# A change to a kernel

A Trainium2 kernel in raw Bass. Each change is traced through the code before it is run; then its result is given, and at the end why.

## The inputs

From the reference program:

~~~python
kernel_name = 'mk_macaron_d1_jaxref_r4_6b8d65'
~~~

The reference program's inputs, by name, type and shape:

~~~text
L0_attn_x: float32 [2, 2048, 256]
L0_attn_wq: float32 [16, 256, 16]
L0_attn_bq: float32 [16, 1, 16]
L0_attn_wk: float32 [16, 256, 16]
L0_attn_bk: float32 [16, 1, 16]
L0_attn_wv: float32 [16, 256, 16]
L0_attn_bv: float32 [16, 1, 16]
L0_attn_wo: float32 [256, 256]
L0_attn_bo: float32 [256]
L0_ffn_k0: bool [512, 1024]
L0_ffn_k1: bool [1024, 1024]
L0_ffn_k2: bool [1024, 256]
L0_ffn_s0: float32 []
L0_ffn_s1: float32 []
L0_ffn_s2: float32 []
~~~

## The kernel

This version passes the check below. Parts that the changes do not touch are left out, as marked.

~~~python
from contextlib import ExitStack
from dataclasses import dataclass, replace
import concourse.bass as bass
from concourse import mybir
F32 = mybir.dt.float32
F16 = mybir.dt.float16
BF16 = mybir.dt.bfloat16
U8 = mybir.dt.uint8
I32 = mybir.dt.int32
ACT = mybir.ActivationFunctionType
ALU = mybir.AluOpType
AX = mybir.AxisListType
P = 128
BANK = 512
EPS = 1e-5
@dataclass
class Step:
    kind: str
    u: int = 0
    m: int = 0
    on_act: bool = True
    lo: int = 0
    hi: int = 0
    n: int = 0
    bank: int = 0
    mm: int = 0
    act: int = 0
    dve: int = 0
    hi_dve: int = 0
    free_act: int = 0
    free_dve: int = 0
    def last(self):
        return self.hi == self.n
FILLS = {
    "turn_x": (4, 0.75, (1, 1), (0, 2)),
    "turn_at": (4, 0.75, (1, 0), (0, 1)),
    "l1": (4, 1, (1, 1), (0, 2)),
    "l2": (16, 1, (1, 1), (0, 2)),
    "l3": (32, 0.5, (0, 1), (0, 1)),
    "qk": (2, 4, (1, 1), (0, 2)),
    "gqk": (2, 4, (1, 0), (1, 0)),
    "sq": (1, 1, (0, 1), (0, 1)),
    "v": (4, 2, (0, 2), (0, 2)),
    "out": (4, 2, (0, 1), (0, 1)),
    "range": (1, 1, (0, 3), (0, 3)),
}
class Numbers:
    def __init__(self):
        self.mm = self.act = self.dve = self.turn = 0
        self.held = [(0, 0)] * 8
    def lay(self, s, ring):
        n, _, helped, alone = FILLS[s.kind]
        s.lo, s.hi, s.n = 0, n, n
        s.bank = ring[self.turn % len(ring)]
        self.turn += 1
        s.free_act, s.free_dve = self.held[s.bank]
        add_act, add_dve = helped if s.on_act else alone
        self.mm, self.act, self.dve = self.mm + 1, self.act + add_act, self.dve + add_dve
        s.mm, s.act, s.dve, s.hi_dve = self.mm, self.act, self.dve, self.dve - 1
        self.held[s.bank] = (self.act if add_act else 0, self.dve if add_dve else 0)
def build(nc, x, wq, bq, wk, bk, wv, bv, wo_t, bo, k0, k1, k2, s0, s1, s2, out):
# ... lines 62 to 66 left out
    blocks = tokens // BANK
# ... lines 68 to 70 left out
    hpt = P // hd
    va = hd + 1
    key_tiles = seq // P
    qblocks = seq // BANK
    per_bank = BANK // dim
    assert qblocks == 4 and kd == 2 and hd == 16 and heads == 16 and batches == 2
    ACT0_SCALE = 64.0
    ACT1_SCALE = 1.0 / 16.0
    SAFE_SCORE = 60.0
    score_scale = float(hd) ** -0.5
    SAFE_NORMS = 0.98 * SAFE_SCORE * 2.0 / score_scale
    QK_SCALE = 1024.0
    RING = 5
    PROB_SLOTS = 6
    GROUP = 4
    BESIDE = 8.35
    groups = batches * qblocks * heads // GROUP
    group_steps = key_tiles // 2
    att_steps = groups * group_steps
    block_groups = heads // GROUP
    WHOLE = [0, 1, 2, 3, 5, 6, 7]
    SHARED = [5, 6, 7]
    O_BANK = 4
    def qkv(u):
        return [Step("qk", u, 0), Step("qk", u, 1), Step("qk", u, 2), Step("sq", u, 0), Step("qk", u, 3),
                Step("sq", u, 1), Step("v", u, 0), Step("sq", u, 2), Step("v", u, 1), Step("sq", u, 3)]
    def norm_turn(kind, u):
        return [Step("norm", u, kind), Step("xn", u, kind)]
    def turns(kind, u):
        return [Step(kind, u, k) for k in range(kd)]
    def from_attention(u):
        return ([Step("fetch", u, half) for half in range(kd)],
                [Step("heads", u, c) for c in range(kd * tpb)], [Step("out", u, m) for m in range(2)])
    def layers(u, ahead, behind):
        steps, divide, project = [], [], []
        after = behind is not None and behind < blocks
        if after:
            steps += norm_turn(1, behind)
        elif behind == blocks:
            steps.append(Step("peak"))
        if ahead is not None:
            if ahead >= blocks:
                fetch, divide, project = from_attention(ahead)
                steps += fetch
        early = after and behind % qblocks == qblocks - 1
        for m in range(kh):
            if m == 2 and ahead is not None and ahead < blocks:
                steps += norm_turn(0, ahead)
            if early and m == 3:
                steps += turns("turn_at", behind) + qkv(behind)
                if behind == qblocks - 1:
                    steps.append(Step("stage"))
            if project and m == kh - 2:
                steps += project + norm_turn(2, ahead)
            if m == kh - 2:
                if ahead is not None and not project:
                    steps += turns("turn_x", ahead)
                if after and not early:
                    steps += turns("turn_at", behind)
            steps.append(Step("l2", u, m))
            if m:
                steps += divide[2 * m - 2:2 * m]
        if project:
            steps += turns("turn_x", ahead)
        if ahead is not None:
            steps += [Step("l1", ahead, m) for m in range(kh)]
        if after and not early:
            steps += qkv(behind)
        if behind == blocks:
            steps.append(Step("range", blocks - 1))
        return steps + [Step("l3", u, t) for t in range(tpb // per_bank)] + [Step("load", u + RING - 1)]
    side = norm_turn(0, 0) + [Step("w0", 0, 0)] + turns("turn_x", 0) + [Step("w0", 0, 1), Step("w1")]
    side += [Step("l1", 0, m) for m in range(kh)]
    for u in range(2 * blocks):
        side += layers(u, u + 1 if u + 1 < 2 * blocks else None, u - 1 if 0 < u <= blocks + 1 else None)
    side = [s for s in side if s.kind != "load" or s.u < 2 * blocks]
    numbers = Numbers()
    work = []
    find = {}
    def lay(s, ring, on_act):
        s.on_act = on_act
        if s.kind in FILLS:
            numbers.lay(s, ring)
        find[s.kind, s.u, s.m] = s
        work.append(s)
    while not (side[0].kind == "l2" and side[0].u == qblocks + 1):
        lay(side.pop(0), WHOLE, True)
    scores_free = max(numbers.held[b][0] for b in range(4)), max(numbers.held[b][1] for b in range(4))
    credit = 0.0
    for n in range(att_steps):
        work.append(Step("att", n))
        credit += BESIDE
        while side and credit > 0:
            s = side[0]
            if s.kind == "fetch" and n < group_steps * (block_groups * (s.u - blocks) + 2 * (s.m + 1)):
                credit = 0.0
                break
            s.on_act = False
            if s.kind not in FILLS:
                lay(side.pop(0), SHARED, False)
                continue
            if not s.n:
                numbers.lay(s, SHARED)
                find[s.kind, s.u, s.m] = s
                s.hi = 0
            cost = FILLS[s.kind][1]
            lo = s.hi
            while s.hi < s.n and credit > 0:
                s.hi += 1
                credit -= cost
            work.append(replace(s, lo=lo))
            if s.hi == s.n:
                s.lo = 0
                side.pop(0)
        if n == group_steps * (groups // 2 - 1):
            assert ("v", blocks - 1, 1) in find
    work.append(Step("att_end"))
    tail_at = len(work)
    while side:
        lay(side.pop(0), WHOLE, True)
    done_fast = (numbers.mm, numbers.act, numbers.dve)
    again_a, again_b = len(work), 0
    redo = 2 * blocks
    for i in range(blocks):
        if i + 1 < RING:
            lay(Step("load", redo + i), WHOLE, True)
    for i in range(blocks):
        u = redo + i
        for s in norm_turn(1, u) + turns("turn_at", u) + [Step("gqk", u, n) for n in range(2 * kd)] + [
# ... lines 200 to 203 left out
    done_inputs = (numbers.mm, numbers.act, numbers.dve)
    redo_out = redo + blocks
    for i in range(blocks):
        u = redo_out + i
        fetch, divide, project = from_attention(u)
        for s in fetch + divide + project + norm_turn(2, u) + turns("turn_x", u) + [Step("l1", u, m) for m in range(kh)] + [
                Step("l2", u, m) for m in range(kh)] + [Step("l3", u, t) for t in range(tpb // per_bank)]:
            lay(s, WHOLE, True)
        if u + RING - 1 < redo_out + blocks:
            lay(Step("load", u + RING - 1), WHOLE, True)
    def block_of(u):
        return u % blocks
    norm_no, turned = {}, []
    for s in work:
        if s.kind == "norm":
            norm_no[s.u, s.m] = len(turned)
            turned.append(find["turn_at" if s.m == 1 else "turn_x", s.u, kd - 1].mm)
    stores, last_norm = {}, {}
    for s in work:
        if s.kind == "l3":
            stores[s.u] = 1
        if s.kind == "norm":
            last_norm[s.u] = norm_no[s.u, s.m]
    def stores_until(u):
        return 32 * sum(stores.get(v, 0) for v in range(u % RING, u + 1, RING))
    with ExitStack() as ctx:
        def sb(name, shape, dt):
            return ctx.enter_context(nc.sbuf_tensor(name, shape, dt))
        def sem(name):
            return ctx.enter_context(nc.semaphore(name))
        pe, dve, act, pool, sp = nc.tensor, nc.vector, nc.scalar, nc.gpsimd, nc.sync
        psum = ctx.enter_context(nc.psum_tensor("psum", [P, 8, BANK], F32))
        x_sb = sb("x_sb", [P, RING, tpb, dim], F32)
        v_sb = sb("v_sb", [P, tokens // P, heads, va], F32)
        w0 = sb("w0", [P, kd, hidden], F16)
        w1 = sb("w1", [P, kh, hidden], F16)
# ... lines 240 to 248 left out
        h0_hi = sb("h0_hi", [P, kh, BANK], F16)
        h0_lo = sb("h0_lo", [P, kh, BANK], F16)
# ... lines 251 to 253 left out
        q_st = sb("q_st", [P, 4, BANK], F16)
        k_st = sb("k_st", [P, 4, seq], F16)
        xn = sb("xn", [P, 2, tpb, dim], F32)
        xt_hi = sb("xt_hi", [P, kd, BANK], F16)
        xt_lo = sb("xt_lo", [P, kd, BANK], F16)
        at = sb("at", [P, kd, BANK], F32)
# ... lines 260 to 283 left out
        def internal(name, shape, dt):
            return nc.dram_tensor(name, shape, dt, kind="Internal").ap()
# ... lines 286 to 293 left out
        x0_in = [sem(f"x0_in{t}") for t in range(tpb)]
        k0_in = [sem(f"k0_in{k}") for k in range(kd)]
        scal_in, k1_in, k2_in, weights_in = (sem(n) for n in ("scal_in", "k1_in", "k2_in", "weights_in"))
        piece_out = [sem(f"piece_out{n}") for n in range(2 * kd)]
        staged = [sem(f"staged{n}") for n in range(2)]
        o_out = [sem(f"o_out{n}") for n in range(2)]
        att_in = [sem(f"att_in{n}") for n in range(kd)]
        consts, scal_done, table_seed, table_ready = (
            sem(n) for n in ("consts", "scal_done", "table_seed", "table_ready"))
        w0_done, w1_act, w1_dve, w2_done, qk_scaled = (
            sem(n) for n in ("w0_done", "w1_act", "w1_dve", "w2_done", "qk_scaled"))
        mm_done, act_done, dve_done = sem("mm_done"), sem("act_done"), sem("dve_done")
        ln, ln_x, squared, peaked, bo_added = (sem(n) for n in ("ln", "ln_x", "squared", "peaked", "bo_added"))
        qk_sem, exp_sem, pv_sem = sem("qk"), sem("exp"), sem("pv")
        o_copied, den_inv, att_ready = sem("o_copied"), sem("den_inv"), sem("att_ready")
        g_zero, g_in, g_pe, g_max, g_mout, g_mrow, g_exp, g_pv, g_o = (
            sem(n) for n in ("g_zero", "g_in", "g_pe", "g_max", "g_mout", "g_mrow", "g_exp", "g_pv", "g_o"))
        g_out = [sem(f"g_out{n}") for n in range(2)]
        CONSTS = 6
        IDENT = 3
        SCALARS = 10
        WEIGHTS_IN = 16 * 10
        LN_STEPS = 2 * tpb + 14
        STAGE = 16 * 2 * 2 * GROUP
        O_MOVE = 16 * 2 * GROUP
        O_ZEROED = 1
# ... lines 320 to 323 left out
        def wait_hi(engine, s):
            if s.on_act:
                engine.wait_ge(act_done, s.act)
            else:
                engine.wait_ge(dve_done, s.hi_dve)
        def x_loads(u):
            return u // RING + 1 - (u % RING == 0)
        def load_x(u):
            i = block_of(u)
            ts = slice(i * tpb, (i + 1) * tpb)
            sp.dma_start(x_sb[:, u % RING], (x_tiles if u < blocks else x1_tiles)[:, ts, :]).then_inc(x_in[u % RING], 16)
        def act_loads():
            for n, s in enumerate((s0, s1, s2)):
                act.dma_start(scal[:, n:n + 1], s.broadcast_to((P, 1))).then_inc(scal_in, 16)
            for k in range(kd):
                act.dma_start(k0_raw[:, k::kd, :], k0.rearrange("(h k p) n -> p k h n", p=P, k=kd)[:, k]
                              ).then_inc(k0_in[k], 16)
# ... lines 341 to 375 left out
        def pool_scalars():
            pool.wait_ge(scal_in, 16 * 3)
            pool.tensor_scalar(scal[:, 3:6], scal[:, 0:3], 0.0, None, ALU.is_lt).then_inc(scal_done, 1)
            pool.tensor_scalar(scal[:, 6:9], scal[:, 0:3], 0.0, None, ALU.is_gt).then_inc(scal_done, 1)
            pool.wait_ge(scal_done, 2)
            pool.tensor_tensor(scal[:, 6:9], scal[:, 6:9], scal[:, 3:6], ALU.subtract).then_inc(scal_done, 1)
            pool.wait_ge(scal_done, 3)
            w1_factor = ACT1_SCALE / ACT0_SCALE
            pool.tensor_scalar(scal[:, 12:13], scal[:, 6:7], 2.0 * ACT0_SCALE, None, ALU.mult).then_inc(scal_done, 1)
            pool.tensor_scalar(scal[:, 13:14], scal[:, 7:8], 2.0 * w1_factor, None, ALU.mult).then_inc(scal_done, 1)
            pool.tensor_scalar(scal[:, 14:15], scal[:, 7:8], -w1_factor, None, ALU.mult).then_inc(scal_done, 1)
            pool.tensor_tensor(scal[:, 9:12], scal[:, 0:3], scal[:, 6:9], ALU.mult).then_inc(scal_done, 1)
            pool.wait_ge(scal_done, 7)
# ... lines 389 to 394 left out
        def dve_w0(m):
            cols = slice(m * hidden // 2, (m + 1) * hidden // 2)
            for k in range(kd):
                dve.wait_ge(k0_in[k], 16)
                dve.tensor_tensor(w0[:, k, cols], k0_raw[:, k, cols], k0_raw[:, kd + k, cols], ALU.subtract
                                  ).then_inc(w0_done, 1)
        def dve_w1():
            dve.wait_ge(k1_in, 16)
            for k in range(1, kh, 2):
                dve.tensor_scalar(w1[:, k, :], k1_raw[:, k, :], scal[:, 13:14], scal[:, 14:15], ALU.mult, ALU.add
                                  ).then_inc(w1_dve, 1)
        def act_w1():
            act.wait_ge(k1_in, 16)
            act.wait_ge(scal_done, SCALARS)
            for k in range(0, kh, 2):
                act.activation(w1[:, k, :], k1_raw[:, k, :], ACT.Identity, scale=scal[:, 13:14], bias=scal[:, 14:15]
                               ).then_inc(w1_act, 1)
        def pe_steps(steps):
            for s in steps:
                if s.kind == "att":
                    pe_attention(s.u)
                elif s.kind == "att_end":
                    pe_values(att_steps - 1)
                    pe.wait_ge(exp_sem, 4 * att_steps)
                elif s.kind in FILLS:
                    pe_fill(s)
        def pe_fill(s):
            u, m, bank = s.u, s.m, s.bank
            if s.lo == 0:
                if s.free_act:
                    pe.wait_ge(act_done, s.free_act)
                if s.free_dve:
                    pe.wait_ge(dve_done, s.free_dve)
            for j in range(s.lo, s.hi):
                if s.kind in ("turn_x", "turn_at"):
                    n = norm_no[u, 1 if s.kind == "turn_at" else 0 if u < blocks else 2]
                    if j == 0 and m == 0:
                        pe.wait_ge(ln_x, tpb * (n + 1))
                        pe.wait_ge(consts, IDENT)
                    mm = pe.transpose(psum[:, bank, j * P:(j + 1) * P], xn[:, n % 2, j, m * P:(m + 1) * P], ident[:])
                elif s.kind == "l1":
                    half, k = divmod(j, kd)
                    if m == 0 and half == 0:
                        wait_hi(pe, find["turn_x", u, k])
                        if u == 0:
                            pe.wait_ge(w0_done, k + 1)
                    if u == 0 and m == kh // 2 and j < kd:
                        pe.wait_ge(w0_done, kd + k + 1)
                    if m == 0 and half == 1:
                        pe.wait_ge(dve_done, find["turn_x", u, k].dve)
                    mm = pe.matmul(psum[:, bank, :], w0[:, k, m * P:(m + 1) * P], (xt_hi, xt_lo)[half][:, k, :],
                                   start=(j == 0), stop=(j == s.n - 1))
                elif s.kind == "l2":
                    half, k = divmod(j, kh)
                    if m == 0 and half == 0:
                        wait_hi(pe, find["l1", u, k])
                        if u == 0 and k % 2 == 0:
                            pe.wait_ge(w1_act, k // 2 + 1)
                        if u == 0 and k % 2 == 1:
                            pe.wait_ge(w1_dve, k // 2 + 1)
                    if m == 0 and half == 1:
                        pe.wait_ge(dve_done, find["l1", u, k].dve)
                    mm = pe.matmul(psum[:, bank, :], w1[:, k, m * P:(m + 1) * P], (h0_hi, h0_lo)[half][:, k, :],
                                   start=(j == 0), stop=(j == s.n - 1))
                elif s.kind == "l3":
                    t, jj = divmod(j, 2 * kh)
                    half, k = divmod(jj, kh)
                    if m == 0 and t == 0 and half == 0:
                        wait_hi(pe, find["l2", u, k])
                        if u == 0:
                            pe.wait_ge(w2_done, 1)
                    if m == 0 and t == 0 and half == 1:
                        pe.wait_ge(dve_done, find["l2", u, k].dve)
                    tile = m * per_bank + t
                    mm = pe.matmul(psum[:, bank, t * dim:(t + 1) * dim], (h1_hi, h1_lo)[half][:, k, tile * P:(tile + 1) * P],
                                   w2[:, k, :], start=(jj == 0), stop=(jj == 2 * kh - 1))
                elif s.kind in ("qk", "gqk"):
                    if m == 0:
                        turn = find["turn_at", u, j]
                        if turn.on_act:
                            pe.wait_ge(act_done, turn.act)
                        else:
                            pe.wait_ge(dve_done, turn.dve)
# ... lines 478 to 481 left out
                elif s.kind == "sq":
                    pe.wait_ge(squared, 2 * kd * u + m + 1)
                    pe.wait_ge(consts, CONSTS)
                    mm = pe.matmul(psum[:, bank, :], head_ones[:], square[:, m % 2, :], start=True, stop=True)
# ... lines 486 to 490 left out
                    src, w = (at, wv_sb) if s.kind == "v" else (att_t, wo_sb)
                    mm = pe.matmul(psum[:, bank, t * dim:(t + 1) * dim], src[:, k, tile * P:(tile + 1) * P],
                                   w[:, k, :], start=(k == 0), stop=(k == kd - 1))
                elif s.kind == "range":
                    pe.wait_ge(peaked, 3)
                    mm = pe.transpose(psum[0:1, bank, 0:P], flag_f[:, kd:kd + 1], ident[:])
            if s.last():
                mm.then_inc(mm_done, 1)
        def out_no(u):
            return u - blocks if u < redo else u - redo_out + blocks
        def ready_after(u, m):
            return 2 * tpb * out_no(u) + tpb + per_bank * (m + 1)
        def pe_scores(n, tile):
            g, tp = divmod(n, group_steps)
            t = 2 * tp + tile
            for pair in range(2):
                e = 4 * n + 2 * tile + pair
                if e >= 2:
                    pe.wait_ge(exp_sem, e - 1)
                slot = g % 2 * 2 + pair
                for r in range(2):
                    rows = slice(64 * r, 64 * r + 64)
                    mm = pe.matmul(psum[:, 2 * pair + r, :], k_st[rows, slot, t * P:(t + 1) * P], q_st[rows, slot, :],
                                   start=True, stop=True)
                mm.then_inc(qk_sem, 1)
        def pe_values(n):
            g, tp = divmod(n, group_steps)
            b, g4 = g // (qblocks * block_groups), g % block_groups
            for tile in range(2):
                t = 2 * tp + tile
                if t == 0:
                    pe.wait_ge(o_copied, O_ZEROED + g)
                    pe.wait_ge(dve_done, find["v", (b + 1) * qblocks - 1, 1].dve)
                for j in range(GROUP):
                    e = 4 * n + 2 * tile + j // 2
                    if j % 2 == 0:
                        pe.wait_ge(exp_sem, e + 1)
                    mm = pe.matmul(psum[32 * j:32 * j + va, O_BANK, :], v_sb[:, b * key_tiles + t, GROUP * g4 + j, :],
                                   prob[:, e % PROB_SLOTS, j % 2, :], start=(t == 0), stop=(t == key_tiles - 1))
                mm.then_inc(pv_sem, 1)
        def pe_attention(n):
            if n == 0:
                pe.wait_ge(act_done, scores_free[0])
                pe.wait_ge(dve_done, scores_free[1])
            if n % group_steps == 0:
                g = n // group_steps
                pe.wait_ge(staged[g % 2], STAGE * (g // 2 + 1))
            pe_scores(n, 0)
            if n:
                pe_values(n - 1)
            pe_scores(n, 1)
        def act_steps(steps):
            for s in steps:
                u, m, bank = s.u, s.m, s.bank
                if s.kind == "att":
                    act_attention(s.u)
                elif s.kind == "w1":
                    act_w1()
                elif not s.on_act or s.kind not in FILLS or not s.last():
                    continue
                elif s.kind == "turn_x":
                    act.wait_ge(mm_done, s.mm)
                    act.activation(xt_hi[:, m, :], psum[:, bank, :], ACT.Copy).then_inc(act_done, 1)
                elif s.kind == "turn_at":
                    act.wait_ge(mm_done, s.mm)
                    act.activation(at[:, m, :], psum[:, bank, :], ACT.Copy).then_inc(act_done, 1)
                elif s.kind in ("l1", "l2"):
                    hi = (h0_hi if s.kind == "l1" else h1_hi)[:, m, :]
                    act.wait_ge(mm_done, s.mm)
                    act.activation(hi, psum[:, bank, :], ACT.Relu).then_inc(act_done, 1)
                elif s.kind == "qk":
                    act.wait_ge(qk_scaled, 4)
                    act.wait_ge(mm_done, s.mm)
                    if u:
                        act.wait_ge(piece_out[m], 16 * u)
                    bias = (bq_sb, bk_sb)[m % 2][:, m // 2:m // 2 + 1]
                    act.activation(piece[:, m, 0, :], psum[:, bank, :], ACT.Identity, bias=bias).then_inc(act_done, 1)
                elif s.kind == "gqk":
                    act.wait_ge(mm_done, s.mm)
                    if u > redo:
                        act.wait_ge(piece_out[m], 16 * (blocks + u - redo))
                    else:
                        act.wait_ge(piece_out[m], 16 * blocks)
                    bias = (bq_sb, bk_sb)[m % 2][:, m // 2:m // 2 + 1]
                    act.activation(g_piece(m), psum[:, bank, :], ACT.Identity, bias=bias).then_inc(act_done, 1)
        def act_attention(n):
            for tile in range(2):
                for pair in range(2):
                    e = 4 * n + 2 * tile + pair
                    act.wait_ge(qk_sem, e + 1)
                    if e >= PROB_SLOTS:
                        act.wait_ge(pv_sem, (e - PROB_SLOTS) // 2 + 1)
                    act.activation(prob[:, e % PROB_SLOTS], psum[:, 2 * pair:2 * pair + 2, :], ACT.Exp,
                                   scale=score_scale / QK_SCALE ** 2).then_inc(exp_sem, 1)
        def dve_steps(steps):
            for s in steps:
                u, m, bank = s.u, s.m, s.bank
                if s.kind == "att":
                    if s.u and s.u % group_steps == 0:
                        dve_o(s.u // group_steps - 1)
                elif s.kind == "att_end":
                    dve_o(groups - 1)
                elif s.kind == "norm":
                    dve_norm(s)
                elif s.kind == "xn":
                    dve_xn(s)
                elif s.kind == "heads":
                    dve_heads(s)
                elif s.kind == "peak":
                    dve_peak()
                elif s.kind == "w0":
                    dve_w0(m)
                elif s.kind == "w1":
                    dve_w1()
                elif s.kind not in FILLS or not s.last():
                    continue
                elif s.kind == "turn_x":
                    if s.on_act:
                        dve.wait_ge(act_done, s.act)
                    else:
                        dve.wait_ge(mm_done, s.mm)
                        dve.tensor_copy(xt_hi[:, m, :], psum[:, bank, :]).then_inc(dve_done, 1)
                        dve.wait_ge(dve_done, s.hi_dve)
                    dve.tensor_tensor(xt_lo[:, m, :], psum[:, bank, :], xt_hi[:, m, :], ALU.subtract).then_inc(dve_done, 1)
                elif s.kind == "turn_at":
                    if not s.on_act:
                        dve.wait_ge(mm_done, s.mm)
                        dve.tensor_copy(at[:, m, :], psum[:, bank, :]).then_inc(dve_done, 1)
                elif s.kind in ("l1", "l2"):
                    hi, lo = (h0_hi, h0_lo) if s.kind == "l1" else (h1_hi, h1_lo)
                    if s.on_act:
                        dve.wait_ge(act_done, s.act)
                    else:
                        dve.wait_ge(mm_done, s.mm)
                        dve.tensor_scalar(hi[:, m, :], psum[:, bank, :], 0.0, None, ALU.max).then_inc(dve_done, 1)
                        dve.wait_ge(dve_done, s.hi_dve)
                    dve.scalar_tensor_tensor(lo[:, m, :], psum[:, bank, :], 0.0, hi[:, m, :], ALU.max, ALU.subtract
                                             ).then_inc(dve_done, 1)
                elif s.kind == "l3":
                    xs = x_sb[:, u % RING, m * per_bank:(m + 1) * per_bank, :].rearrange("p a b -> p (a b)")
                    dve.wait_ge(mm_done, s.mm)
                    dve.scalar_tensor_tensor(xs, psum[:, bank, :], out_factor, xs, ALU.mult, ALU.add).then_inc(dve_done, 1)
                elif s.kind == "qk":
                    bias = (bq_sb, bk_sb)[m % 2][:, m // 2:m // 2 + 1]
                    dve.wait_ge(qk_scaled, 4)
                    if s.on_act:
                        dve.wait_ge(act_done, s.act)
                    else:
                        dve.wait_ge(mm_done, s.mm)
                        dve.wait_ge(piece_out[m], 16 * u)
                        dve.tensor_scalar(piece[:, m, 0, :], psum[:, bank, :], bias, None, ALU.add).then_inc(dve_done, 1)
                        dve.wait_ge(dve_done, s.hi_dve)
                    dve.scalar_tensor_tensor(piece[:, m, 1, :], psum[:, bank, :], bias, piece[:, m, 0, :],
                                             ALU.add, ALU.subtract).then_inc(dve_done, 1)
                elif s.kind == "sq":
                    dve.wait_ge(mm_done, s.mm)
                    dve.reduce_max(norms[:, m % 2, m // 2, u:u + 1], psum[:, bank, :], AX.X).then_inc(dve_done, 1)
                elif s.kind == "v":
                    dve.wait_ge(mm_done, s.mm)
                    for t in range(per_bank):
                        dve.tensor_tensor(v_sb[:, block_of(u) * tpb + m * per_bank + t, :, 0:hd],
                                          psum[:, bank, t * dim:(t + 1) * dim].rearrange("p (h e) -> p h e", e=hd),
                                          bv_sb[:].rearrange("p (h e) -> p h e", e=hd), ALU.add).then_inc(dve_done, 1)
                elif s.kind == "out":
                    xs = x_sb[:, u % RING, m * per_bank:(m + 1) * per_bank, :].rearrange("p a b -> p (a b)")
                    dve.wait_ge(bo_added, out_no(u) + 1)
                    dve.wait_ge(mm_done, s.mm)
                    dve.tensor_tensor(xs, psum[:, bank, :], xs, ALU.add).then_inc(dve_done, 1)
                elif s.kind == "range":
                    dve_range(s)
        def dve_norm(s):
            u, n = s.u, norm_no[s.u, s.m]
            m, base = moment[:, n % 2], LN_STEPS * n
            if s.m == 2:
                dve.wait_ge(dve_done, find["out", u, 1].dve)
            elif s.m == 1 and u < blocks:
                dve.wait_ge(dve_done, find["l3", u, 1].dve)
            elif u:
                dve.wait_ge(x_in[u % RING], 16 * x_loads(u))
            for t in range(tpb):
                if u == 0:
                    dve.wait_ge(x0_in[t], 16)
                dve.bn_stats(stats[:, t, :], x_sb[:, u % RING, t, :]).then_inc(ln, 1)
            dve.wait_ge(ln, base + tpb)
            for t in range(tpb):
                dve.bn_aggr(m[:, t, :], stats[:, t, :]).then_inc(ln, 1)
            dve.wait_ge(ln, base + 2 * tpb)
            var, minus_half, square_y, factor = (root[:, k, :] for k in range(4))
            dve.tensor_scalar(var, m[:, :, 1], EPS, None, ALU.add).then_inc(ln, 1)
            dve.wait_ge(ln, base + 2 * tpb + 1)
            dve.tensor_scalar(root_i[:, 0, :], var.bitcast(I32), 1, None, ALU.logical_shift_right).then_inc(ln, 1)
            dve.tensor_scalar(minus_half, var, -0.5, None, ALU.mult).then_inc(ln, 1)
            dve.wait_ge(ln, base + 2 * tpb + 3)
            dve.tensor_scalar(root_i[:, 1, :], root_i[:, 0, :], -1.0, float(0x5f3759df), ALU.mult, ALU.add).then_inc(ln, 1)
            y = root_i[:, 1, :].bitcast(F32)
            for k in range(3):
                at_k = base + 2 * tpb + 4 + 3 * k
                dve.wait_ge(ln, at_k)
                dve.tensor_tensor(square_y, y, y, ALU.mult).then_inc(ln, 1)
                if k == 2 and n == 0:
                    dve.wait_ge(scal_done, SCALARS)
                if k == 2:
                    dve.tensor_scalar(root[:, 5, :], y, 1.0 if s.m == 1 else scal[:, 12:13], None, ALU.mult
                                      ).then_inc(ln, 1)
                    y, at_k = root[:, 5, :], at_k + 1
                dve.wait_ge(ln, at_k + 1)
                dve.tensor_tensor(factor, square_y, minus_half, ALU.mult).then_inc(ln, 1)
                dve.wait_ge(ln, at_k + 2)
                to = rstd[:, n % 2, :] if k == 2 else root[:, 4, :] if k == 0 else root_i[:, 0, :].bitcast(F32)
                dve.scalar_tensor_tensor(to, factor, 1.5, y, ALU.add, ALU.mult).then_inc(ln, 1)
                y = to
        def dve_xn(s):
            u, n = s.u, norm_no[s.u, s.m]
            dve.wait_ge(ln, LN_STEPS * (n + 1))
            if n >= 2:
                dve.wait_ge(mm_done, turned[n - 2])
            for t in range(tpb):
                dve.tensor_scalar(xn[:, n % 2, t, :], x_sb[:, u % RING, t, :], moment[:, n % 2, t, 0:1],
                                  rstd[:, n % 2, t:t + 1], ALU.subtract, ALU.mult).then_inc(ln_x, 1)
        def dve_heads(s):
            half, c = divmod(s.m, tpb)
            no = out_no(s.u)
            cols = slice(c * P, (c + 1) * P)
            dve.wait_ge(att_in[half], 16 * 2 * (no + 1))
            dve.reciprocal(den_t[:, half, cols], den_t[:, half, cols]).then_inc(den_inv, 1)
            dve.wait_ge(den_inv, 2 * tpb * no + s.m + 1)
            dve.tensor_tensor(att_t[:, half, cols], att_t[:, half, cols], den_t[:, half, cols], ALU.mult
                              ).then_inc(att_ready, 1)
        def dve_o(g):
            dve.wait_ge(pv_sem, key_tiles * (g + 1))
            if g >= 2:
                dve.wait_ge(o_out[g % 2], O_MOVE * (g // 2))
            dve.tensor_copy(o_sb[:, g % 2, :], psum[:, O_BANK, :]).then_inc(o_copied, 1)
        def dve_peak():
            dve.wait_ge(dve_done, find["sq", blocks - 1, 2 * kd - 1].dve)
            dve.tensor_reduce(peak[:], norms[:], AX.X, ALU.max).then_inc(peaked, 1)
            dve.wait_ge(peaked, 1)
            dve.tensor_tensor(flag_f[:, 0:kd], peak[:, 0, :], peak[:, 1, :], ALU.add).then_inc(peaked, 1)
            dve.wait_ge(peaked, 2)
            dve.reduce_max(flag_f[:, kd:kd + 1], flag_f[:, 0:kd], AX.X).then_inc(peaked, 1)
        def dve_range(s):
            dve.wait_ge(mm_done, s.mm)
            dve.reduce_max(flag_f[0:1, 0:1], psum[0:1, s.bank, 0:P], AX.X).then_inc(dve_done, 1)
            dve.wait_ge(dve_done, s.dve - 2)
            dve.tensor_scalar(flag_f[0:1, 1:2], flag_f[0:1, 0:1], SAFE_NORMS * QK_SCALE ** 2, None, ALU.is_le
                              ).then_inc(dve_done, 1)
            dve.wait_ge(dve_done, s.dve - 1)
            dve.tensor_scalar(flag[:], flag_f[0:1, 1:2], -1.0, 1.0, ALU.mult, ALU.add).then_inc(dve_done, 1)
        def pool_steps(steps):
            for s in steps:
                u, m = s.u, s.m
                if s.kind == "qk" and s.last():
                    wait_hi(pool, s)
                    if 2 * kd * u + m >= 2:
                        v, k = (u, m - 2) if m >= 2 else (u - 1, m + 2)
                        pool.wait_ge(mm_done, find["sq", v, k].mm)
                    pool.tensor_tensor(square[:, m % 2, :], piece[:, m, 0, :], piece[:, m, 0, :], ALU.mult
                                       ).then_inc(squared, 1)
                elif s.kind == "out" and m == 0 and s.lo == 0:
                    pool.wait_ge(x_in[u % RING], 16 * x_loads(u))
                    pool.tensor_tensor(x_sb[:, u % RING], x_sb[:, u % RING],
                                       bo_sb[:].unsqueeze(1).broadcast_to((P, tpb, dim)), ALU.add).then_inc(bo_added, 1)
        def sp_steps(steps):
            for s in steps:
                u, m = s.u, s.m
                if s.kind == "att":
                    if s.u % group_steps == 0:
                        g = s.u // group_steps
                        if g + 1 < groups:
                            sp_stage(g + 1)
                        if g:
                            sp_o(g - 1)
                elif s.kind == "stage":
                    sp_stage(u)
                elif s.kind == "att_end":
                    sp_o(groups - 1)
                elif s.kind == "load":
                    sp_load(u)
                elif s.kind == "fetch":
                    sp_fetch(u, m)
                elif s.kind not in FILLS or not s.last():
                    continue
                elif s.kind == "qk":
                    sp.wait_ge(dve_done, s.dve)
                    dst = qk_dram[m % 2, :, m // 2 * P:(m // 2 + 1) * P, u * BANK:(u + 1) * BANK]
                    sp.dma_start(dst.rearrange("c p t -> p c t"), piece[:, m]).then_inc(piece_out[m], 16)
                elif s.kind == "gqk":
                    i = block_of(u)
                    sp.wait_ge(act_done, s.act)
                    sp.dma_start(gqk_dram[m % 2, m // 2 * P:(m // 2 + 1) * P, i * BANK:(i + 1) * BANK], g_piece(m)
                                 ).then_inc(piece_out[m], 16)
                elif s.kind == "l3":
                    ts = slice(block_of(u) * tpb + m * per_bank, block_of(u) * tpb + (m + 1) * per_bank)
                    sp.wait_ge(dve_done, s.dve)
                    sp.dma_start((x1_tiles if u < blocks else out_tiles)[:, ts, :],
                                 x_sb[:, u % RING, m * per_bank:(m + 1) * per_bank, :]).then_inc(x_out[u % RING], 16)
        def sp_load(u):
            old = u - RING
            if old >= 0:
                if stores_until(old):
                    sp.wait_ge(x_out[old % RING], stores_until(old))
                sp.wait_ge(ln_x, tpb * (last_norm[old] + 1))
            if u >= blocks:
                i = block_of(u)
                sp.wait_ge(x_out[i % RING], stores_until(i))
            load_x(u)
        def sp_stage(g):
            b, g4 = g // (qblocks * block_groups), g % block_groups
            qb = g // block_groups
            if g % (qblocks * block_groups) == 0:
                for n in range(2 * kd):
                    sp.wait_ge(piece_out[n], 16 * qblocks * (b + 1))
            if g >= 2:
                sp.wait_ge(qk_sem, 2 * key_tiles * (g - 1))
            keys = slice(b * seq, (b + 1) * seq)
            queries = slice(qb * BANK, (qb + 1) * BANK)
            for j in range(GROUP):
                slot, row = g % 2 * 2 + j // 2, 64 * (j % 2)
                hrows = slice((GROUP * g4 + j) * hd, (GROUP * g4 + j + 1) * hd)
                for c in range(2):
                    rows = slice(row + 2 * c * hd, row + 2 * (c + 1) * hd)
                    sp.dma_start(k_st[rows, slot, :], qk_dram[1, c:c + 1, hrows, keys].broadcast_to((2, hd, seq))
                                 ).then_inc(staged[g % 2], 16)
                    sp.dma_start(q_st[rows, slot, :], qk_dram[0, :, hrows, queries]).then_inc(staged[g % 2], 16)
        def sp_o(g):
            qb, g4 = divmod(g, block_groups)
            cols = slice(qb * BANK, (qb + 1) * BANK)
            sp.wait_ge(o_copied, O_ZEROED + g + 1)
            for j in range(GROUP):
                h = GROUP * g4 + j
                sp.dma_start(att_dram[h * hd:(h + 1) * hd, cols], o_sb[32 * j:32 * j + hd, g % 2, :]
                             ).then_inc(o_out[g % 2], 16)
                sp.dma_start(den_dram[h:h + 1, cols], o_sb[32 * j + hd:32 * j + va, g % 2, :]).then_inc(o_out[g % 2], 16)
        def sp_fetch(u, half):
            i, no = block_of(u), out_no(u)
            if u < redo:
# ... lines 827 to 848 left out
        G_IN = 16 * 2
        G_PE = key_tiles + 1 + key_tiles * qblocks
        G_MAX = key_tiles + 1
        def g_piece(m):
            return prob[:, m // 2, m % 2, :]
# ... lines 854 to 901 left out
        def pe_maxima_values(n, b, h, qb, t):
            e = (n * qblocks + qb) * key_tiles + t
            pe.wait_ge(g_exp, e + 1)
            if t == 0 and n * qblocks + qb >= 2:
                pe.wait_ge(g_o, n * qblocks + qb - 1)
            pe.matmul(psum[0:va, 4 + qb % 2, :], v_sb[:, b * key_tiles + t, h, :], gp[:, e % 4, :],
                      start=(t == 0), stop=(t == key_tiles - 1)).then_inc(g_pv, 1)
        def act_maxima():
            for n in range(len(all_heads)):
                for qb in range(qblocks):
                    for t in range(key_tiles):
                        e = (n * qblocks + qb) * key_tiles + t
                        act.wait_ge(g_pe, G_PE * n + key_tiles + 1 + qb * key_tiles + t + 1)
                        if e >= 4:
                            act.wait_ge(g_pv, e - 3)
                        act.activation(gp[:, e % 4, :], psum[:, t % 2, :], ACT.Exp,
                                       scale=score_scale / QK_SCALE ** 2).then_inc(g_exp, 1)
# ... lines 919 to 954 left out
        for engine in (pe, act, dve, pool, sp):
# ... lines 956 to 993 left out
def kernel(**inputs):
# ... lines 995 to 997 left out
    def features_first(w):
        return np.ascontiguousarray(np.asarray(w).transpose(1, 0, 2)).reshape(w.shape[1], -1)
# ... lines 1000 to 1011 left out
    args = [nc.dram_tensor(n, v.shape, mybir.dt.from_np(v.dtype), kind="ExternalInput").ap()
            for n, v in arrays.items()]
    shape = a["attn_x"].shape
    result = nc.dram_tensor("out_y", shape, F32, kind="ExternalOutput").ap()
# ... lines 1016 to 1019 left out
~~~

## The check

Each version is built for the chip and then run in the instruction-level simulator with its race detector on. The run must end, and the outputs must be finite and agree with the reference within bounds. A version can fail by a data race, a semaphore race, a deadlock, NaN or inf, wrong values, a read of memory that it has not written, or a refusal by the build. The simulator fills memory that was never written with NaN and refuses most reads of bytes that still belong to an earlier tile. The race detector takes semaphore waits and drains, with what follows from them, as order. Queue order serves between TensorE's matmuls and transposes, except in the row-tile case below; on another engine it does not order a compute instruction's write after an earlier compute instruction's read, whatever the distance. It also counts as data races, when nothing orders them, two engines on one PSUM bank and 32-partition quadrant, reads included; two matmuls from different row tiles of one tiling mode into one bank and quadrant; and two Pool instructions in which different Q7 cores both read or both write the same 16 partitions, the cores being counted from each operand's start partition. A wait on an engine's compute instruction covers its earlier compute instructions. Most reads of SBUF or PSUM bytes last written under another tensor's name are refused, padding included.

## Change 1, to the kernel above

~~~diff
--- before.py
+++ after.py
@@ -29,6 +29,7 @@
     hi_dve: int = 0
     free_act: int = 0
     free_dve: int = 0
+    mate: object = None
     def last(self):
         return self.hi == self.n
 FILLS = {
@@ -80,10 +81,10 @@
     score_scale = float(hd) ** -0.5
     SAFE_NORMS = 0.98 * SAFE_SCORE * 2.0 / score_scale
     QK_SCALE = 1024.0
-    RING = 5
-    PROB_SLOTS = 6
+    RING = 4
+    PROB_SLOTS = 8
     GROUP = 4
-    BESIDE = 8.35
+    BESIDE = 8.0
     groups = batches * qblocks * heads // GROUP
     group_steps = key_tiles // 2
     att_steps = groups * group_steps
@@ -116,7 +117,7 @@
         for m in range(kh):
             if m == 2 and ahead is not None and ahead < blocks:
                 steps += norm_turn(0, ahead)
-            if early and m == 3:
+            if early and m == (4 if ahead < blocks else 2):
                 steps += turns("turn_at", behind) + qkv(behind)
                 if behind == qblocks - 1:
                     steps.append(Step("stage"))
@@ -128,8 +129,8 @@
                 if after and not early:
                     steps += turns("turn_at", behind)
             steps.append(Step("l2", u, m))
-            if m:
-                steps += divide[2 * m - 2:2 * m]
+            if m in (1, 3):
+                steps += divide[2 * m - 2:2 * m + 2]
         if project:
             steps += turns("turn_x", ahead)
         if ahead is not None:
@@ -156,34 +157,81 @@
     while not (side[0].kind == "l2" and side[0].u == qblocks + 1):
         lay(side.pop(0), WHOLE, True)
     scores_free = max(numbers.held[b][0] for b in range(4)), max(numbers.held[b][1] for b in range(4))
+    def lay_idle(n):
+        while side and side[0].kind not in FILLS:
+            s = side[0]
+            if s.kind == "fetch" and n <= group_steps * (block_groups * (s.u - blocks) + 2 * (s.m + 1)):
+                break
+            lay(side.pop(0), SHARED, False)
+    def lay_pair(slots):
+        s, t = side[0], side[1]
+        if not s.n:
+            for half in (s, t):
+                half.on_act = False
+                numbers.lay(half, SHARED)
+                find[half.kind, half.u, half.m] = half
+            s.hi = 0
+        lo, s.hi = s.hi, s.hi + slots
+        work.append(replace(s, lo=lo, hi=s.hi, n=2 * s.n, mate=t))
+        if s.hi < 2 * s.n:
+            return False
+        s.lo, s.hi = 0, s.n
+        work.append(replace(t, lo=t.n, hi=t.n))
+        del side[0:2]
+        return True
+    def paired():
+        return side and side[0].kind in ("l1", "l2") and side[0].m % 2 == 0 and side[1].kind == side[0].kind
+    def lay_values(n):
+        work.append(Step("values", n))
+        if (n + 1) % group_steps == 0:
+            work.append(Step("o", n // group_steps))
     credit = 0.0
     for n in range(att_steps):
         work.append(Step("att", n))
-        credit += BESIDE
-        while side and credit > 0:
-            s = side[0]
-            if s.kind == "fetch" and n < group_steps * (block_groups * (s.u - blocks) + 2 * (s.m + 1)):
-                credit = 0.0
-                break
-            s.on_act = False
-            if s.kind not in FILLS:
-                lay(side.pop(0), SHARED, False)
-                continue
-            if not s.n:
-                numbers.lay(s, SHARED)
-                find[s.kind, s.u, s.m] = s
-                s.hi = 0
-            cost = FILLS[s.kind][1]
-            lo = s.hi
-            while s.hi < s.n and credit > 0:
-                s.hi += 1
-                credit -= cost
-            work.append(replace(s, lo=lo))
-            if s.hi == s.n:
-                s.lo = 0
-                side.pop(0)
+        work.append(Step("score", n, 0))
+        lay_idle(n)
+        if paired():
+            first = 5 if side[0].kind == "l2" else 4
+            lay_pair(first)
+            work.append(Step("score", n, 1))
+            lay_pair(8 - first)
+            work.append(Step("score", n, 2))
+            if n:
+                lay_values(n - 1)
+            credit = 0.0
+        else:
+            if n:
+                lay_values(n - 1)
+            work += [Step("score", n, 1), Step("score", n, 2)]
+            credit += BESIDE
+            while credit > 0 and side and side[0].kind in FILLS and (not paired() or side[0].lo < side[0].hi < side[0].n):
+                s = side[0]
+                if not s.n:
+                    s.on_act = False
+                    numbers.lay(s, SHARED)
+                    find[s.kind, s.u, s.m] = s
+                    s.hi = 0
+                cost = FILLS[s.kind][1]
+                lo = s.hi
+                while s.hi < s.n and credit > 0:
+                    s.hi += 1
+                    credit -= cost
+                work.append(replace(s, lo=lo))
+                if s.hi == s.n:
+                    s.lo = 0
+                    side.pop(0)
+                    lay_idle(n)
         if n == group_steps * (groups // 2 - 1):
             assert ("v", blocks - 1, 1) in find
+    work.append(Step("values", att_steps - 1))
+    work.append(Step("o", groups - 1))
+    if side[0].n and side[0].hi < side[0].n or side[0].kind == side[1].kind and side[1].n:
+        if side[1].n:
+            lay_pair(2 * side[0].n - side[0].hi)
+        else:
+            s = side.pop(0)
+            work.append(replace(s, lo=s.hi, hi=s.n))
+            s.lo, s.hi = 0, s.n
     work.append(Step("att_end"))
     tail_at = len(work)
     while side:
@@ -213,6 +261,7 @@
             lay(Step("load", u + RING - 1), WHOLE, True)
     def block_of(u):
         return u % blocks
+    pair_no = {mm: no + 1 for no, mm in enumerate(s.mm for s in work if s.mate and s.last())}
     norm_no, turned = {}, []
     for s in work:
         if s.kind == "norm":
@@ -303,7 +352,8 @@
         w0_done, w1_act, w1_dve, w2_done, qk_scaled = (
             sem(n) for n in ("w0_done", "w1_act", "w1_dve", "w2_done", "qk_scaled"))
         mm_done, act_done, dve_done = sem("mm_done"), sem("act_done"), sem("dve_done")
-        ln, ln_x, squared, peaked, bo_added = (sem(n) for n in ("ln", "ln_x", "squared", "peaked", "bo_added"))
+        ln, ln_x, squared, peaked, bo_added, halves = (
+            sem(n) for n in ("ln", "ln_x", "squared", "peaked", "bo_added", "halves"))
         qk_sem, exp_sem, pv_sem = sem("qk"), sem("exp"), sem("pv")
         o_copied, den_inv, att_ready = sem("o_copied"), sem("den_inv"), sem("att_ready")
         g_zero, g_in, g_pe, g_max, g_mout, g_mrow, g_exp, g_pv, g_o = (
@@ -413,10 +463,16 @@
             for s in steps:
                 if s.kind == "att":
                     pe_attention(s.u)
+                elif s.kind == "score":
+                    for tile, pair in (((0, 0), (0, 1)), ((1, 0),), ((1, 1),))[s.m]:
+                        pe_scores(s.u, tile, pair)
+                elif s.kind == "values":
+                    pe_values(s.u)
                 elif s.kind == "att_end":
-                    pe_values(att_steps - 1)
                     pe.wait_ge(exp_sem, 4 * att_steps)
-                elif s.kind in FILLS:
+                elif s.mate:
+                    pe_pair(s)
+                elif s.kind in FILLS and s.lo < s.hi:
                     pe_fill(s)
         def pe_fill(s):
             u, m, bank = s.u, s.m, s.bank
@@ -500,19 +556,48 @@
             return u - blocks if u < redo else u - redo_out + blocks
         def ready_after(u, m):
             return 2 * tpb * out_no(u) + tpb + per_bank * (m + 1)
-        def pe_scores(n, tile):
+        def pe_pair(s):
+            u, n = s.u, s.mate.n
+            if s.lo == 0:
+                for bank in (s, s.mate):
+                    if bank.free_act:
+                        pe.wait_ge(act_done, bank.free_act)
+                    if bank.free_dve:
+                        pe.wait_ge(dve_done, bank.free_dve)
+            for i in range(s.lo, s.hi):
+                turned, j = divmod(i, n)
+                half, k = divmod(j, n // 2)
+                if i == n:
+                    pe.wait_ge(halves, 2 * pair_no[s.mm])
+                if s.m == 0 and not turned:
+                    before = find["turn_x" if s.kind == "l1" else "l1", u, k]
+                    if half == 0:
+                        wait_hi(pe, before)
+                    else:
+                        pe.wait_ge(dve_done, before.dve)
+                w = (w0 if s.kind == "l1" else w1)[:, k, :]
+                a = ((xt_hi, xt_lo) if s.kind == "l1" else (h0_hi, h0_lo))[half][:, k, :]
+                for bank, first in ((s, 0), (s.mate, 1)):
+                    r = (first + turned) % 2
+                    rows = slice(64 * r, 64 * r + 64)
+                    mm = pe.matmul(psum[:, bank.bank, :], w[rows, bank.m * P:(bank.m + 1) * P], a[rows, :],
+                                   start=(i == 0), stop=(i == 2 * n - 1))
+                    if i == n - 1:
+                        mm.then_inc(halves, 1)
+                    if i == 2 * n - 1:
+                        mm.then_inc(mm_done, 1)
+        def pe_scores(n, tile, pair):
             g, tp = divmod(n, group_steps)
             t = 2 * tp + tile
-            for pair in range(2):
-                e = 4 * n + 2 * tile + pair
-                if e >= 2:
-                    pe.wait_ge(exp_sem, e - 1)
-                slot = g % 2 * 2 + pair
-                for r in range(2):
-                    rows = slice(64 * r, 64 * r + 64)
-                    mm = pe.matmul(psum[:, 2 * pair + r, :], k_st[rows, slot, t * P:(t + 1) * P], q_st[rows, slot, :],
-                                   start=True, stop=True)
-                mm.then_inc(qk_sem, 1)
+            e = 4 * n + 2 * tile + pair
+            if e >= 2:
+                pe.wait_ge(exp_sem, e - 1)
+            slot = g % 2 * 2 + pair
+            for r in range(2):
+                rows = slice(64 * r, 64 * r + 64)
+                mm = pe.matmul(psum[:, 2 * pair + r, :], k_st[rows, slot, t * P:(t + 1) * P], q_st[rows, slot, :],
+                               start=True, stop=True)
+            mm.then_inc(qk_sem, 1)
         def pe_values(n):
             g, tp = divmod(n, group_steps)
             b, g4 = g // (qblocks * block_groups), g % block_groups
@@ -535,10 +620,6 @@
             if n % group_steps == 0:
                 g = n // group_steps
                 pe.wait_ge(staged[g % 2], STAGE * (g // 2 + 1))
-            pe_scores(n, 0)
-            if n:
-                pe_values(n - 1)
-            pe_scores(n, 1)
         def act_steps(steps):
             for s in steps:
                 u, m, bank = s.u, s.m, s.bank
@@ -585,11 +666,8 @@
         def dve_steps(steps):
             for s in steps:
                 u, m, bank = s.u, s.m, s.bank
-                if s.kind == "att":
-                    if s.u and s.u % group_steps == 0:
-                        dve_o(s.u // group_steps - 1)
-                elif s.kind == "att_end":
-                    dve_o(groups - 1)
+                if s.kind == "o":
+                    dve_o(s.u)
                 elif s.kind == "norm":
                     dve_norm(s)
                 elif s.kind == "xn":
@@ -758,12 +836,10 @@
                         g = s.u // group_steps
                         if g + 1 < groups:
                             sp_stage(g + 1)
-                        if g:
-                            sp_o(g - 1)
+                elif s.kind == "o":
+                    sp_o(u)
                 elif s.kind == "stage":
                     sp_stage(u)
-                elif s.kind == "att_end":
-                    sp_o(groups - 1)
                 elif s.kind == "load":
                     sp_load(u)
                 elif s.kind == "fetch":
~~~

### Trace

1. Hunks in order:
 - `mate` field on `Step`.
 - `RING` 5→4 (x_sb, x_in, x_out), `PROB_SLOTS` 6→8 (prob), `BESIDE` 8.0.
 - `early` insertion moves from m==3 to m==4 or 2; `divide` goes in fours after m 1 and 3.
 - New scheduler: `lay_idle`, `lay_pair`, `paired`, `lay_values`; steps "score", "values", "o"; closing of a half-done fill.
 - `pair_no`; semaphore `halves`.
 - `pe_steps` dispatch; `pe_pair` (K=64 row tiles into two of banks 5, 6, 7); `pe_scores` by pair.
 - `dve_steps` and `sp_steps` run `dve_o` and `sp_o` on "o".

2. Sizes. blocks = 8, kh = 8, kd = 2, tpb = 4, group_steps = 8, groups = 32, att_steps = 256. x_sb loses 4·256·4 = 4096 bytes per partition. If prob is 2·512 two-byte elements per slot (declaration left out), it gains 2·2048 = 4096. On that assumption, no net growth.

3. Ring of 4. `load` u+3 comes at the end of layers(u); its old slot owner is u-1. `sp_load` waits for `stores_until(u-1)` and `ln_x` of `last_norm[u-1]`. For u-1 < 8 that norm is norm(1,u-1), at the start of layers(u); for larger u it is norm(2,u-1), earlier still. First trip: load 4 needs norm(1,0) in layers(1). Middle: load 8 in layers(5) needs x_out[0] ≥ 64 and norm(1,4). The count `x_loads(8)` = 8//4+1-1 = 2 matches loads 4 and 8. Redo: u=16 gives 4, matching loads 4, 8, 12, 16; three initial redo loads follow `i + 1 < RING`. The startup loads in `sp_loads` are left out. The visible arithmetic closes.

4. prob with 8 slots. ACT at e waits `pv_sem ≥ (e-8)//2+1`, the count that finishes the tile of e-8, the slot's previous user. At e = 4n+3 this is 2n-2, reached by values(n-2). In the paired branch values(n-1) comes after all scores of n, so ACT needs nothing later than values(n-2). No cycle, and no early overwrite.

5. Scores. The waits remain `exp_sem ≥ e-1`, clearing banks 2·pair and 2·pair+1 from e-2. `qk_sem` still gets 4 per step and 32 per group, so `sp_stage(g)` with 2·16·(g-1) holds. The final PE wait, 4·256, is still reached, because all exps are driven by "att".

6. Pair bookkeeping. Can an odd m lead, or another step split a pair? Insertions occur before m = 2, 4, 6 or after m = 1, 3, so every even l2 has its odd partner next; the l1 steps are consecutive. l2: 2·16 = 32 slots advance 5, 8, 13, 16, ..., 29, 32 in four iterations. l1: 8 slots advance 4, 8 in one. The 5 or 4 never finishes a pair, so the second `lay_pair` in an iteration touches the same pair. The final copy has hi == n == 2·s.n and is `last()`; then `replace(t, lo=t.n, hi=t.n)` is also last. DVE therefore handles s, then t; PE skips t by `s.lo < s.hi`.

7. Arithmetic of `pe_pair`. For l2, n = 16: i = 0..15 covers both halves and all k on rows 0-63 for s and 64-127 for the mate; i = 16..31 swaps rows. Each bank receives every (half, k, row half) once. start is only at i = 0, stop at 31. l1 with n = 4 gives k in 0..1. Both operands use `rows` of the same start, as in the scores matmuls. The result equals the full contraction.

8. Row tiles in one bank. At i = n each bank changes row tile. Before it stands `pe.wait_ge(halves, 2 * pair_no[s.mm])`. Each pair increments `halves` twice at i = n-1, and `pair_no` numbers the final pair copies in work order from 1: pair 1 waits for 2, pair 2 for 4. All increments so far are needed, none later is issued. The wait is met outside row-tile order and closes the bank conflict. Does a pair end on a bank reused by another tile? The next user waits on `free_dve`, whose DVE reads followed mm_done.

9. `mm_done`: s increments last on row tile 1, then the mate on row tile 0. Could the mate's increment satisfy the wait for s.mm? The Trainium skill says for TensorE that matmuls end in program order even when concurrent, and the check counts a wait as covering earlier instructions. The number of t is s.mm+1, the issue order. No finding.

10. Input waits of a pair. At m = 0 and the first pass, half 0 uses `wait_hi` and half 1 waits `before.dve` for every k. The second pass reads the same operands. For l2(5,0) the predecessors l1(5,k) were laid with on_act True, and `find` holds them, so act_done is waited. Later pairs have on_act False, hi_dve = dve-1. The u == 0 weight waits ran earlier on PE. Overwrites: h0 is rewritten by DVE only after l1's mm_done, behind all l2 matmuls of the previous block; xt likewise through transposes.

11. Schedule length and the assertion. Layers 5 and 6: 16 (l2) + 2 (12 of turns at 8) + 4 (l1) + 11 (84 of qkv and l3) = 33 each, to 66. Layers(7): 16+3+1+4+11 = 35, to 101. Layers(8): one pair, to 105; then turn_at(7) and qkv(7). v(7,1) starts after 49 units, in the seventh iteration, n = 111. The assert at n = 120 holds. qk(7,3) ends near 109, so SP reaches its pieces before `sp_stage(16)` at att 120. The value wait at n = 128 is also behind.

12. End of the loop. Layers(8) ends at 136, layers(9) at 164, (10) at 191, (11) at 218, (12) at 245. Eleven iterations remain: two pairs of l2(13), then three of the third, hi = 24. `side[0].hi < side[0].n` is false, but `side[0].kind == side[1].kind and side[1].n` is true, so `lay_pair(32 - 24)` finishes it. fetch(15,1) could not be laid before 256 anyway, so side is not empty.

13. Moved "o". values(8g+7) is followed by o(g), in iteration 8(g+1), before values(8g+8), which waits `o_copied ≥ 1+g+1`. `fetch` now requires n strictly above 8·X, so o(X-1), appended in iteration 8·X, precedes it on SP. Values 255 and o(31) are appended explicitly. `dve_o` waits pv_sem 16·(g+1), all earlier; SP's stage wait is for scores before its att step. Every wait points backwards in work order, except the per-step exp and score exchange of step 5 and Pool's waits at qk 2 and qk 3 for the sq 0 and sq 1 matmuls, which need only the squares of qk 0 and qk 1. The fetch waits in `sp_fetch` are left out.

14. Moved `early`. For u = 4, norms (1,3) and (0,5) still precede turn_at 3 and turn_x 5, and the next norm waits `turned[n-2]` = turn_at 3. For u = 8, turn_at 7 precedes norm(2,9). The eight heads steps are complete after m = 3, before `project` at m = 6. Pool's "out" trigger, `s.lo == 0`, fires on one piece only. The new kinds "score" and "values" fall through on ACT, DVE, Pool and SP, and "o" on ACT and Pool.

15. Weighing. No fault follows. The riskiest new access is the second-pass matmul into a bank just written by the other row tile; `pe.wait_ge(halves, 2 * pair_no[s.mm])` closes it. Remaining doubt lies in omitted uses of RING and in how two row tiles incrementing mm_done are judged. The forecast is a pass.

Verdict before the run: it passes the check (chance of passing: 82 in 100).

### Result

The version passed the check. It also gave the right result on a Trainium2 chip.

## Why change 1 passed

A near version failed with a data race:

~~~text
PsumBankConflict: PSUM bank conflict (core 0): PE WRITE(psum) and the earlier PE WRITE(psum) both use PSUM bank 7, partitions 0-31, and nothing orders them: the earlier instruction is PE instruction #1875 and engine PE is only synchronized with PE instructions through #1866. PSUM collision: two Tensor Engine matmuls from different row tiles (stationary operands at SBUF partitions 0 and 64, tiling mode 64x128) write the same PSUM bank quadrant (partitions 0-127 and 0-127) without ordering. The PE array runs different row tiles of one tiling mode concurrently; on trn2 this is NRT error 1004 (PSUM_COLLISION) at 4 or more fp32 columns per matmul and silently wrong sums at 1-2 columns.
[cut]
~~~

From that version to this one:

~~~diff
--- before.py
+++ after.py
@@ -262,4 +262,5 @@
     def block_of(u):
         return u % blocks
+    pair_no = {mm: no + 1 for no, mm in enumerate(s.mm for s in work if s.mate and s.last())}
     norm_no, turned = {}, []
     for s in work:
@@ -352,5 +353,6 @@
             sem(n) for n in ("w0_done", "w1_act", "w1_dve", "w2_done", "qk_scaled"))
         mm_done, act_done, dve_done = sem("mm_done"), sem("act_done"), sem("dve_done")
-        ln, ln_x, squared, peaked, bo_added = (sem(n) for n in ("ln", "ln_x", "squared", "peaked", "bo_added"))
+        ln, ln_x, squared, peaked, bo_added, halves = (
+            sem(n) for n in ("ln", "ln_x", "squared", "peaked", "bo_added", "halves"))
         qk_sem, exp_sem, pv_sem = sem("qk"), sem("exp"), sem("pv")
         o_copied, den_inv, att_ready = sem("o_copied"), sem("den_inv"), sem("att_ready")
@@ -566,4 +568,6 @@
                 turned, j = divmod(i, n)
                 half, k = divmod(j, n // 2)
+                if i == n:
+                    pe.wait_ge(halves, 2 * pair_no[s.mm])
                 if s.m == 0 and not turned:
                     before = find["turn_x" if s.kind == "l1" else "l1", u, k]
@@ -579,4 +583,6 @@
                     mm = pe.matmul(psum[:, bank.bank, :], w[rows, bank.m * P:(bank.m + 1) * P], a[rows, :],
                                    start=(i == 0), stop=(i == 2 * n - 1))
+                    if i == n - 1:
+                        mm.then_inc(halves, 1)
                     if i == 2 * n - 1:
                         mm.then_inc(mm_done, 1)
~~~

Each `pe_pair` bank is filled from both row tiles. `r = (first + turned) % 2` puts `s` on rows 0-63 and its mate on 64-127 for i = 0..n-1, then swaps them, so at i = n each bank's writes cross to the other row tile.

The rule is in the check's text and the PSUM page: queue order does not serve between two TensorE writes from different row tiles of one tiling mode into one bank and quadrant. The next accumulating matmul alone would be unordered.

The passing version increments `halves` on both matmuls of i = n-1 and stops PE at `pe.wait_ge(halves, 2 * pair_no[s.mm])`. Pair 1 waits for 2, pair 2 for 4, and a wait on these covers all earlier first-pass matmuls. The numbering skips nothing, since each pair has one final copy with `s.mate and s.last()`.

The near version differs only in `pair_no`, the `halves` semaphore, that wait and that increment. Its message names two PE writes to bank 7, stationary operands at partitions 0 and 64, mode 64x128, with PE synchronized only through #1866. The two are likely a first-pass and a second-pass matmul of one pair; the message does not name the source lines. The message and the PSUM page both call this a real collision on trn2 (error 1004 at 4 or more columns). The near version on a chip: not run.

The trace in hindsight. Step 8 decided it: the row-tile change at i = n and the `halves` wait, 2 for pair 1 and 4 for pair 2. Recounted: 33 iterations each for layers 5 and 6, 35 for layers 7, v(7,1) starting at n = 111, and 24 of 32 slots of the third pair of l2(13) done when the loop ends.

Step 9's doubt over two row tiles incrementing `mm_done` is settled for this checker by the pass, and the chip run gave the right result. Step 2 assumed a two-byte `prob` of 2·512 elements per slot, its declaration being left out. Step 3 left the startup loads open and step 13 the waits in `sp_fetch`; the pass shows no fault there.

To carry over. When a change splits a matmul's contraction into row tiles of one tiling mode that accumulate in one PSUM bank, find each point where the bank passes from one row tile to the other and check for a wait there that covers the last matmul before it, or an explicit drain.
